# Start-up and attention-phase scheduling: order of transposes, copies, queries and exponentials, queue of the first expert's weight loads, and an early Exp activation

A Trainium2 kernel in raw Bass, reviewed for correctness before it was run.

## The reference

~~~python
import numpy as np
import jax
import jax.numpy as jnp
def _softmax(x, axis=-1):
    return jax.nn.softmax(x, axis=axis)
def _gelu(x):
    return jax.nn.gelu(x, approximate=True)
def _silu(x):
    return jax.nn.silu(x)
def _sigmoid(x):
    return jax.nn.sigmoid(x)
def _layernorm(x, axis=-1, eps=1e-05):
    m = jnp.mean(x, axis=axis, keepdims=True)
    v = jnp.var(x, axis=axis, keepdims=True)
    return (x - m) / jnp.sqrt(v + eps)
def _scatter_add(tgt, idx, src, axis=0):
    return tgt.at[idx].add(src)
def _segment_sum(src, seg, n):
    return jax.ops.segment_sum(src, seg, n)
kernel_name = 'mk_cond_resid_d2_seqx_r4_89a3e4'
def setup_inputs(seed: int=0):
    np.random.seed(seed)
    _w = jnp.asarray
    def _rec_inputs():
        import jax
        import jax.numpy as jnp
        _rk = jax.random.key(seed)
        x = 7.22e-05 + 1 * jax.random.normal(jax.random.fold_in(_rk, 1), (8, 256, 256), jnp.float32)
        _lenS = 256 - jax.random.randint(jax.random.fold_in(_rk, 7), (8,), 0, max(1, 256 // 4) + 1, jnp.int32)
        _lenS2 = 256 - jax.random.randint(jax.random.fold_in(_rk, 8), (8,), 0, max(1, 256 // 4) + 1, jnp.int32)
        fside_BxSxS_0 = 4.13588e-05 + 0.999923 * jax.random.normal(jax.random.fold_in(_rk, 11), (8, 256, 256), jnp.float32)
        itok_B_0_5 = jax.random.randint(jax.random.fold_in(_rk, 12), (8,), 0, 6, jnp.int32)
        fside_Bx8_0 = jax.random.uniform(jax.random.fold_in(_rk, 13), (8, 8), jnp.float32, 0.0, 0.556406)
        condB_sharedgateprob = jax.random.uniform(jax.random.fold_in(_rk, 14), (8,), jnp.float32, 0.0, 0.794948)
        return (x, fside_BxSxS_0, itok_B_0_5, fside_Bx8_0, condB_sharedgateprob)
    x, fside_BxSxS_0, itok_B_0_5, fside_Bx8_0, condB_sharedgateprob = _rec_inputs()
    def _L0_cond_setup():
        import jax, jax.numpy as jnp
        import numpy as np
        B, S, D = (8, 256, 256)
        NUM_STAGES = 6
        key = jax.random.key(seed)
        k1, k2, k3, k4, k5 = jax.random.split(key, 5)
        return {'query': jax.random.normal(k1, (B, S, D), dtype=jnp.float32), 'key': jax.random.normal(k2, (B, S, D), dtype=jnp.float32), 'value': jax.random.normal(k3, (B, S, D), dtype=jnp.float32), 'braak_embed': jax.random.normal(k4, (NUM_STAGES, D), dtype=jnp.float32), 'braak_stages': jax.random.randint(k5, (B,), 0, NUM_STAGES, dtype=jnp.int64)}
    _L0_cond_all = _L0_cond_setup()
    _L0_cond_in = {k: v for k, v in _L0_cond_all.items() if k in ('braak_embed',)}
    del _L0_cond_all
    def _L1_cond_setup():
        import jax, jax.numpy as jnp
        import numpy as np
        E, B, S, D, F = (8, 2, 256, 256, 1024)
        key = jax.random.key(seed)
        ks = jax.random.split(key, 9)
        sc_d = 1.0 / np.sqrt(D)
        sc_f = 1.0 / np.sqrt(F)
        hidden_states = jax.random.normal(ks[0], (B, S, D), dtype=jnp.float32)
        gating_probs = jax.nn.softmax(jax.random.normal(ks[1], (B, E), dtype=jnp.float32), axis=-1)
        shared_gate_prob = jax.nn.sigmoid(jax.random.normal(ks[2], (B, 1), dtype=jnp.float32))
        Wg = jax.random.normal(ks[3], (E, D, F), dtype=jnp.float32) * sc_d
        Wu = jax.random.normal(ks[4], (E, D, F), dtype=jnp.float32) * sc_d
        Wd = jax.random.normal(ks[5], (E, F, D), dtype=jnp.float32) * sc_f
        Sg = jax.random.normal(ks[6], (D, F), dtype=jnp.float32) * sc_d
        Su = jax.random.normal(ks[7], (D, F), dtype=jnp.float32) * sc_d
        Sd = jax.random.normal(ks[8], (F, D), dtype=jnp.float32) * sc_f
        return {'hidden_states': hidden_states, 'gating_probs': gating_probs, 'shared_gate_prob': shared_gate_prob, 'Wg': Wg, 'Wu': Wu, 'Wd': Wd, 'Sg': Sg, 'Su': Su, 'Sd': Sd}
    _L1_cond_all = _L1_cond_setup()
    _L1_cond_in = {k: v for k, v in _L1_cond_all.items() if k in ('Wg', 'Wu', 'Wd', 'Sg', 'Su', 'Sd')}
    del _L1_cond_all
    return {'x': x, 'fside_BxSxS_0': fside_BxSxS_0, 'itok_B_0_5': itok_B_0_5, 'fside_Bx8_0': fside_Bx8_0, 'condB_sharedgateprob': condB_sharedgateprob, 'L0_cond_braak_embed': _L0_cond_in['braak_embed'], 'L1_cond_Wg': _L1_cond_in['Wg'], 'L1_cond_Wu': _L1_cond_in['Wu'], 'L1_cond_Wd': _L1_cond_in['Wd'], 'L1_cond_Sg': _L1_cond_in['Sg'], 'L1_cond_Su': _L1_cond_in['Su'], 'L1_cond_Sd': _L1_cond_in['Sd']}
def reference(x, fside_BxSxS_0, itok_B_0_5, fside_Bx8_0, condB_sharedgateprob, L0_cond_braak_embed, L1_cond_Wg, L1_cond_Wu, L1_cond_Wd, L1_cond_Sg, L1_cond_Su, L1_cond_Sd):
    import jax
    import jax.numpy as jnp
    def _L0_cond_ref(query, key, value, braak_embed, braak_stages):
        import jax, jax.numpy as jnp
        import numpy as np
        B, S, D = (8, 256, 256)
        NUM_STAGES = 6
        bias = braak_embed[braak_stages][..., None]
        q = query + bias
        attn = jnp.einsum('bsd,btd->bst', q, key)
        attn = jax.nn.softmax(attn, axis=-1)
        return jnp.einsum('bst,btd->bsd', attn, value)
    def _L1_cond_ref(hidden_states, gating_probs, shared_gate_prob, Wg, Wu, Wd, Sg, Su, Sd):
        import jax, jax.numpy as jnp
        import numpy as np
        E, B, S, D, F = (8, 2, 256, 256, 1024)
        h = hidden_states
        g = jnp.einsum('bsd,edf->ebsf', h, Wg)
        u = jnp.einsum('bsd,edf->ebsf', h, Wu)
        expert_outs = jnp.einsum('ebsf,efd->ebsd', jax.nn.silu(g) * u, Wd)
        expert_output = jnp.einsum('be,ebsd->bsd', gating_probs, expert_outs)
        shared = jnp.einsum('bsf,fd->bsd', jax.nn.silu(h @ Sg) * (h @ Su), Sd)
        sg = shared_gate_prob[:, :, None]
        return (1.0 - sg) * expert_output + sg * shared
    x = x + _L0_cond_ref(x, fside_BxSxS_0, fside_BxSxS_0, L0_cond_braak_embed, itok_B_0_5)
    x = x + _L1_cond_ref(x, fside_Bx8_0, condB_sharedgateprob[:, None], L1_cond_Wg, L1_cond_Wu, L1_cond_Wd, L1_cond_Sg, L1_cond_Su, L1_cond_Sd)
    return x
_drawn_inputs = setup_inputs
def setup_inputs(seed=0):
    import zlib
    import numpy as np
    out = dict(_drawn_inputs(seed))
    spreads = {}
    factors = {}
    for name, (base, spread) in spreads.items():
        noise = np.random.default_rng([zlib.crc32(name.encode()), seed]).standard_normal(out[name].shape)
        drawn = base * np.exp(spread * noise) if base else spread * noise
        out[name] = jnp.asarray(drawn.astype(out[name].dtype))
    for name, factor in factors.items():
        out[name] = (out[name] * factor).astype(out[name].dtype)
    return out
~~~

## The kernel before

This version passed the check below.

~~~python
from contextlib import ExitStack
import concourse.bass as bass
from concourse import mybir
P = 128
F32 = mybir.dt.float32
F32R = mybir.dt.float32r
I32 = mybir.dt.int32
ALU = mybir.AluOpType
ACT = mybir.ActivationFunctionType
AX_X = mybir.AxisListType.X
def build(nc, x, key, stage, gating, shared_gate, embed, wg, wu, wd, sg, su, sd, out):
    B, S, D = x.shape
    E, _, F = wg.shape
    STAGES = embed.shape[0]
    DT = D // P
    ST = S // P
    FT = F // P
    BLK = 512
    BPB = BLK // S
    NB = B * S // BLK
    STEPS = NB * FT
    LAG = 2
    LAST = STEPS - FT
    assert D == 2 * P and S == 2 * P and NB == 4 and FT == 8 and B % 2 == 0
    with ExitStack() as ctx:
        def sb(name, shape, dt=F32):
            return ctx.enter_context(nc.sbuf_tensor(name, shape, dt))
        def sem(name):
            return ctx.enter_context(nc.semaphore(name))
        ident = sb("ident", [P, P])
        xn = [sb(f"xn{i}", [P, ST, D]) for i in range(2)]
        kn = [sb(f"kn{i}", [P, ST, D]) for i in range(2)]
        vn = [sb(f"vn{i}", [P, ST, D]) for i in range(2)]
        bias = sb("bias", [P, B, S])
        stage_sb = sb("stage_sb", [1, B], I32)
        qT = [sb(f"qT{i}", [P, DT, S]) for i in range(2)]
        kT = [sb(f"kT{i}", [P, DT, S]) for i in range(2)]
        probs = [sb(f"probs{i}", [P, ST, S]) for i in range(2)]
        probsT = sb("probsT", [P, ST, S])
        row_max = sb("row_max", [P, 2, ST])
        neg_max = sb("neg_max", [P, 2, ST])
        row_sum = sb("row_sum", [P, 2, ST])
        row_inv = sb("row_inv", [P, 2, ST])
        acc = sb("acc", [P, DT, B * S])
        x1hi = sb("x1hi", [P, DT, B * S], F32R)
        x1lo = sb("x1lo", [P, DT, B * S], F32R)
        gate_bc = sb("gate_bc", [P, B * E])
        shared_bc = sb("shared_bc", [P, B])
        unshared = sb("unshared", [P, B])
        coef = sb("coef", [P, (E + 1) * B])
        up_in = sb("up_in", [P, 2 * DT, F])
        down_in = sb("down_in", [P, FT, D])
        up_hi = sb("up_hi", [P, 2 * DT, F], F32R)
        up_lo = sb("up_lo", [P, 2 * DT, F], F32R)
        down_hi = sb("down_hi", [P, FT, D], F32R)
        down_lo = sb("down_lo", [P, FT, D], F32R)
        silu = [sb(f"silu{i}", [P, BLK]) for i in range(2)]
        h = [sb(f"h{i}", [P, BLK]) for i in range(2)]
        h_hi = [sb(f"h_hi{i}", [P, BLK], F32R) for i in range(2)]
        h_lo = [sb(f"h_lo{i}", [P, BLK], F32R) for i in range(2)]
        y = [sb(f"y{i}", [P, 2, D]) for i in range(2 * NB)]
        bank = [ctx.enter_context(nc.psum_tensor(f"bank{i}", [P, 512], F32)) for i in range(8)]
        xT_ps, g_ps = bank[0:2], bank[0:2]
        kT_ps, u_ps = bank[2:4], bank[2:4]
        s_ps, probsT_ps, attn_ps = bank[4:6], bank[6], bank[7]
        down_ps = [bank[4:6], bank[6:8]]
        out_ps = [down_ps[n % 2] for n in range(NB - 1)] + [g_ps]
        ident_zeroed = sem("ident_zeroed")
        ident_ready = sem("ident_ready")
        stage_loaded = sem("stage_loaded")
        first_bias_loaded = [sem(f"first_bias_loaded{i}") for i in range(2)]
        bias_loaded = sem("bias_loaded")
        x_loaded = [sem(f"x_loaded{i}") for i in range(2)]
        k_loaded = [sem(f"k_loaded{i}") for i in range(2)]
        v_loaded = [sem(f"v_loaded{i}") for i in range(2)]
        gates_loaded = sem("gates_loaded")
        unshared_ready = sem("unshared_ready")
        coef_ready = sem("coef_ready")
        xT_done = sem("xT_done")
        kT_done = sem("kT_done")
        xT_copied = sem("xT_copied")
        kT_copied = sem("kT_copied")
        q_ready = sem("q_ready")
        scores_done = sem("scores_done")
        max_ready = sem("max_ready")
        neg_ready = sem("neg_ready")
        exp_done = sem("exp_done")
        inv_ready = sem("inv_ready")
        probs_ready = sem("probs_ready")
        probsT_done = sem("probsT_done")
        probsT_copied = sem("probsT_copied")
        attn_done = sem("attn_done")
        x1_ready = sem("x1_ready")
        x1hi_ready = sem("x1hi_ready")
        x1lo_ready = sem("x1lo_ready")
        w_loaded = sem("w_loaded")
        w_hi_ready = sem("w_hi_ready")
        w_ready = sem("w_ready")
        g_done = sem("g_done")
        u_done = sem("u_done")
        silu_done = sem("silu_done")
        h_done = sem("h_done")
        h_hi_ready = sem("h_hi_ready")
        h_ready = sem("h_ready")
        down_done = sem("down_done")
        down_free = sem("down_free")
        out_T_done = sem("out_T_done")
        y_ready = sem("y_ready")
        y_stored = sem("y_stored")
        UP_LOADS = 3 * 16
        def cols(b, n=1):
            return bass.ds(b * S, n * S)
        def w_tile(up, down, f):
            return up[:, :, bass.ds(f * P, P)], down[:, bass.ds(f, 1), :]
        block = ctx.enter_context(nc.Block())
        @block.sync
        def _(sp):
            def load_rows(dst, src, b, loaded):
                sp.dma_start(dst, src[bass.ds(b, 1)].rearrange("o (t p) d -> p (o t) d", p=P)).then_inc(loaded, 16)
            load_rows(xn[0][:, :, :], x, 0, x_loaded[0])
            load_rows(kn[0][:, :, :], key, 0, k_loaded[0])
            load_rows(xn[1][:, :, :], x, 1, x_loaded[1])
            load_rows(kn[1][:, :, :], key, 1, k_loaded[1])
            sp.wait_ge(stage_loaded, 16)
            for b in range(B):
                row = sp.value_load(stage_sb[0:1, b:b + 1], min_val=0, max_val=STAGES - 1)
                sp.dma_start(bias[:, b, :], embed[bass.ds(row, 1), :].partition_broadcast(P)).then_inc(
                    first_bias_loaded[b] if b < 2 else bias_loaded, 16)
                if b < 2:
                    load_rows(vn[b][:, :, :], key, b, v_loaded[b])
            sp.dma_start(gate_bc[:, :], gating.rearrange("(o b) e -> o (b e)", o=1).partition_broadcast(P)).then_inc(gates_loaded, 16)
            sp.dma_start(shared_bc[:, :], shared_gate.rearrange("(o b) -> o b", o=1).partition_broadcast(P)).then_inc(gates_loaded, 16)
            def load_xk(b, slot):
                sp.wait_ge(xT_done, b - 1)
                load_rows(xn[slot][:, :, :], x, b, x_loaded[slot])
                sp.wait_ge(kT_done, b - 1)
                load_rows(kn[slot][:, :, :], key, b, k_loaded[slot])
            def load_v(b, slot):
                sp.wait_ge(attn_done, b - 1)
                load_rows(vn[slot][:, :, :], key, b, v_loaded[slot])
            load_xk(2, 0)
            load_xk(3, 1)
            with sp.Fori(2, B - 3, 2) as b:
                for i in range(2):
                    load_xk(b + (i + 2), i)
                    load_v(b + i, i)
            load_v(B - 2, 0)
            load_v(B - 1, 1)
            def load_expert(g_src, u_src, d_src, e):
                sp.wait_ge(w_ready, e * FT)
                sp.dma_start(up_in[:, 0:DT, :], g_src).then_inc(w_loaded, 16)
                sp.dma_start(up_in[:, DT:2 * DT, :], u_src).then_inc(w_loaded, 16)
                sp.dma_start(down_in[:, :, :], d_src).then_inc(w_loaded, 16)
            with sp.Fori(1, E) as e:
                load_expert(wg[bass.ds(e, 1)].rearrange("o (t p) f -> p (o t) f", p=P),
                            wu[bass.ds(e, 1)].rearrange("o (t p) f -> p (o t) f", p=P),
                            wd[bass.ds(e, 1)].rearrange("o (t p) d -> p (o t) d", p=P), e)
            load_expert(sg.rearrange("(t p) f -> p t f", p=P), su.rearrange("(t p) f -> p t f", p=P),
                        sd.rearrange("(t p) d -> p t d", p=P), E)
            rows = out.rearrange("b s d -> (b s) d").rearrange("(n t p) d -> n p t d", t=2, p=P)
            for n in range(2 * NB):
                sp.wait_ge(y_ready, n + 1)
                sp.dma_start(rows[n], y[n][:, :, :]).then_inc(y_stored, 16)
            sp.wait_ge(y_stored, 2 * NB * 16)
        @block.tensor
        def _(pe):
            def transpose_xk(b, slot):
                pe.wait_ge(x_loaded[slot], 16 * (b // 2) + 16)
                for d in range(DT):
                    for t in range(ST):
                        last = pe.transpose(xT_ps[slot][:, d * S + t * P:d * S + (t + 1) * P],
                                            xn[slot][:, t, d * P:(d + 1) * P], ident[:, :])
                last.then_inc(xT_done, 1)
                pe.wait_ge(k_loaded[slot], 16 * (b // 2) + 16)
                for d in range(DT):
                    for t in range(ST):
                        last = pe.transpose(kT_ps[slot][:, d * S + t * P:d * S + (t + 1) * P],
                                            kn[slot][:, t, d * P:(d + 1) * P], ident[:, :])
                last.then_inc(kT_done, 1)
            def scores(b, slot):
                pe.wait_ge(q_ready, b + 1)
                pe.wait_ge(kT_copied, b + 1)
                for t in range(ST):
                    for d in range(DT):
                        last = pe.matmul(s_ps[slot][:, t * S:(t + 1) * S], qT[slot][:, d, t * P:(t + 1) * P],
                                         kT[slot][:, d, :], start=(d == 0), stop=(d == DT - 1))
                last.then_inc(scores_done, 1)
            def transpose_probs(b, slot):
                pe.wait_ge(probs_ready, b + 1)
                for k in range(ST):
                    for t in range(ST):
                        last = pe.transpose(probsT_ps[:, k * S + t * P:k * S + (t + 1) * P],
                                            probs[slot][:, t, k * P:(k + 1) * P], ident[:, :])
                last.then_inc(probsT_done, 1)
            def attend(b, slot):
                pe.wait_ge(v_loaded[slot], 16 * (b // 2) + 16)
                pe.wait_ge(probsT_copied, b + 1)
                if not (isinstance(b, int) and b == 0):
                    pe.wait_ge(x1_ready, b)
                for d in range(DT):
                    for k in range(ST):
                        last = pe.matmul(attn_ps[:, d * S:(d + 1) * S], vn[slot][:, k, d * P:(d + 1) * P],
                                         probsT[:, k, :], start=(k == 0), stop=(k == ST - 1))
                last.then_inc(attn_done, 1)
            def up(j):
                n, f = j // FT % NB, j % FT
                for ps, at, done in ((g_ps, 0, g_done), (u_ps, DT, u_done)):
                    for d in range(DT):
                        for k, (w, a) in enumerate(((up_hi, x1lo), (up_hi, x1hi), (up_lo, x1hi))):
                            last = pe.matmul(ps[j % 2][:, :], w[:, at + d, f * P:(f + 1) * P],
                                             a[:, d, n * BLK:(n + 1) * BLK],
                                             start=(d == 0 and k == 0), stop=(d == DT - 1 and k == 2))
                    last.then_inc(done, 1)
            def down(j):
                n, f = j // FT % NB, j % FT
                for d in range(DT):
                    for k, (w, a) in enumerate(((down_hi, h_lo), (down_hi, h_hi), (down_lo, h_hi))):
                        last = pe.matmul(down_ps[n % 2][d][:, :], w[:, f, d * P:(d + 1) * P], a[j % 2][:, :],
                                         start=(f == 0 and k == 0), stop=(f == FT - 1 and k == 2))
                last.then_inc(down_done, 1)
            def expert_steps(e, last):
                for j in range(STEPS):
                    a = j + LAG
                    if a < STEPS or not last:
                        pe.wait_ge(h_done, e * STEPS + a - 1)
                        if a < FT:
                            pe.wait_ge(w_ready, e * FT + a + 1)
                        if a >= STEPS:
                            pe.wait_ge(w_ready, e * FT + FT + a - STEPS + 1)
                        if a % FT == 0:
                            pe.wait_ge(x1lo_ready, BPB * (a // FT % NB + 1))
                        up(a)
                    pe.wait_ge(h_ready, e * STEPS + j + 1)
                    if j % FT == 0:
                        pe.wait_ge(down_free, e * B + BPB * (j // FT + 1))
                        if last and j // FT >= 2:
                            pe.wait_ge(y_ready, 2 * (j // FT - 1))
                    down(j)
                    if last and j >= FT and j % FT == LAG:
                        transpose_out(j // FT - 1)
                if last:
                    transpose_out(NB - 1)
            def transpose_out(n):
                for half in range(2):
                    pe.wait_ge(down_free, E * B + BPB * (n + 2) + half + 1)
                    for t in range(2):
                        for d in range(DT):
                            c = n * BLK + (2 * half + t) * P
                            last = pe.transpose(out_ps[n][half][:, t * D + d * P:t * D + (d + 1) * P],
                                                acc[:, d, c:c + P], ident[:, :])
                    last.then_inc(out_T_done, 1)
            pe.wait_ge(ident_ready, 1)
            transpose_xk(0, 0)
            scores(0, 0)
            transpose_xk(1, 1)
            with pe.Fori(1, B - 2, 2) as b:
                for i in range(2):
                    slot = (1 + i) % 2
                    transpose_probs(b + (i - 1), 1 - slot)
                    scores(b + i, slot)
                    transpose_xk(b + (i + 1), 1 - slot)
                    attend(b + (i - 1), 1 - slot)
            transpose_probs(B - 2, 0)
            scores(B - 1, 1)
            attend(B - 2, 0)
            pe.wait_ge(w_ready, 1)
            pe.wait_ge(x1lo_ready, BPB)
            up(0)
            transpose_probs(B - 1, 1)
            pe.wait_ge(w_ready, 2)
            up(1)
            attend(B - 1, 1)
            with pe.Fori(0, E) as e:
                expert_steps(e, False)
            expert_steps(E, True)
        @block.scalar
        def _(act):
            act.dma_start(stage_sb[:, :], stage.rearrange("(o b) -> o b", o=1)).then_inc(stage_loaded, 16)
            act.wait_ge(k_loaded[0], 16)
            act.dma_start(up_in[:, 0:DT, :], wg[0].rearrange("(t p) f -> p t f", p=P)).then_inc(w_loaded, 16)
            act.dma_start(up_in[:, DT:2 * DT, :], wu[0].rearrange("(t p) f -> p t f", p=P)).then_inc(w_loaded, 16)
            act.dma_start(down_in[:, :, :], wd[0].rearrange("(t p) d -> p t d", p=P)).then_inc(w_loaded, 16)
            def copy_x(b, slot):
                act.wait_ge(xT_done, b + 1)
                act.copy(acc[:, :, cols(b)], xT_ps[slot][:, :].rearrange("p (d s) -> p d s", d=DT)).then_inc(xT_copied, 1)
            def copy_k(b, slot):
                act.wait_ge(kT_done, b + 1)
                act.copy(kT[slot][:, :, :], kT_ps[slot][:, :].rearrange("p (d s) -> p d s", d=DT)).then_inc(kT_copied, 1)
            def exponentials(b, slot):
                act.wait_ge(neg_ready, b + 1)
                for t in range(ST):
                    last = act.activation(probs[slot][:, t, :], s_ps[slot][:, t * S:(t + 1) * S], ACT.Exp,
                                          bias=neg_max[:, slot, t:t + 1], accum_out=row_sum[:, slot, t:t + 1])
                last.then_inc(exp_done, 1)
            def copy_probsT(b):
                act.wait_ge(probsT_done, b + 1)
                act.copy(probsT[:, :, :], probsT_ps[:, :].rearrange("p (k s) -> p k s", k=ST)).then_inc(probsT_copied, 1)
            def x1_high(b):
                act.wait_ge(x1_ready, b + 1)
                act.copy(x1hi[:, :, cols(b)], acc[:, :, cols(b)]).then_inc(x1hi_ready, 1)
            def gate(t, j):
                act.wait_ge(g_done, t + 1)
                act.activation(silu[j % 2][:, :], g_ps[j % 2][:, :], ACT.Silu).then_inc(silu_done, 1)
            def weights_high(f):
                (up_s, down_s), (up_d, down_d) = w_tile(up_in, down_in, f), w_tile(up_hi, down_hi, f)
                act.copy(up_d, up_s)
                act.copy(down_d, down_s).then_inc(w_hi_ready, 1)
            copy_x(0, 0)
            copy_k(0, 0)
            copy_x(1, 1)
            exponentials(0, 0)
            copy_k(1, 1)
            act.wait_ge(w_loaded, UP_LOADS)
            with act.Fori(1, B - 2, 2) as b:
                for i in range(2):
                    slot = (1 + i) % 2
                    copy_probsT(b + (i - 1))
                    copy_x(b + (i + 1), 1 - slot)
                    exponentials(b + i, slot)
                    copy_k(b + (i + 1), 1 - slot)
                    weights_high(b + (i - 1))
                    x1_high(b + (i - 1))
            copy_probsT(B - 2)
            weights_high(FT - 2)
            exponentials(B - 1, 1)
            x1_high(B - 2)
            copy_probsT(B - 1)
            gate(0, 0)
            weights_high(FT - 1)
            gate(1, 1)
            x1_high(B - 1)
            with act.Fori(0, E) as e:
                for j in range(STEPS):
                    gate(e * STEPS + j + LAG, j + LAG)
                    if j == LAST:
                        act.wait_ge(w_loaded, (e + 2) * UP_LOADS)
                    if j >= LAST:
                        act.wait_ge(down_done, e * STEPS + j + 1)
                        weights_high(j - LAST)
            for j in range(STEPS):
                if j + LAG < STEPS:
                    gate(E * STEPS + j + LAG, j + LAG)
                if j > FT and j % FT == LAG:
                    n = j // FT - 1
                    for half in range(2):
                        act.wait_ge(out_T_done, 2 * n + half + 1)
                        act.copy(y[2 * n + half][:, :, :],
                                 out_ps[n][half][:, :].rearrange("p (t d) -> p t d", t=2)).then_inc(y_ready, 1)
            for half in range(2):
                act.wait_ge(out_T_done, 2 * NB - 1 + half)
                act.copy(y[2 * NB - 2 + half][:, :, :],
                         out_ps[NB - 1][half][:, :].rearrange("p (t d) -> p t d", t=2)).then_inc(y_ready, 1)
        @block.vector
        def _(dve):
            def queries(b, slot):
                dve.wait_ge(xT_copied, b + 1)
                if isinstance(b, int):
                    dve.wait_ge(first_bias_loaded[b], 16)
                else:
                    dve.wait_ge(bias_loaded, 16 * (B - 2))
                dve.tensor_tensor(qT[slot][:, :, :], acc[:, :, cols(b)],
                                  bias[:, bass.ds(b, 1), :].broadcast_to([P, DT, S]), ALU.add).then_inc(q_ready, 1)
            def maxima(b, slot):
                dve.wait_ge(scores_done, b + 1)
                dve.tensor_reduce(row_max[:, slot, :], s_ps[slot][:, :].rearrange("p (t s) -> p t s", t=ST),
                                  AX_X, ALU.max).then_inc(max_ready, 1)
                dve.wait_ge(max_ready, b + 1)
                dve.tensor_scalar(neg_max[:, slot, :], row_max[:, slot, :], -1.0, None, ALU.mult).then_inc(neg_ready, 1)
            def normalise(b, slot):
                dve.wait_ge(exp_done, b + 1)
                dve.reciprocal(row_inv[:, slot, :], row_sum[:, slot, :]).then_inc(inv_ready, 1)
                dve.wait_ge(inv_ready, b + 1)
                for t in range(ST):
                    last = dve.tensor_scalar(probs[slot][:, t, :], probs[slot][:, t, :],
                                             row_inv[:, slot, t:t + 1], None, ALU.mult)
                last.then_inc(probs_ready, 1)
            def residual(b):
                dve.wait_ge(attn_done, b + 1)
                return dve.tensor_tensor(acc[:, :, cols(b)], attn_ps[:, :].rearrange("p (d s) -> p d s", d=DT),
                                         acc[:, :, cols(b)], ALU.add).then_inc(x1_ready, 1)
            def x1_low(b):
                dve.wait_ge(x1hi_ready, b + 1)
                dve.tensor_tensor(x1lo[:, :, cols(b)], acc[:, :, cols(b)], x1hi[:, :, cols(b)].bitcast(F32),
                                  ALU.subtract).then_inc(x1lo_ready, 1)
            def hidden(t, j):
                dve.wait_ge(silu_done, t + 1)
                dve.wait_ge(u_done, t + 1)
                dve.tensor_tensor(h[j % 2][:, :], u_ps[j % 2][:, :], silu[j % 2][:, :], ALU.mult).then_inc(h_done, 1)
                dve.wait_ge(h_done, t + 1)
                if j >= LAG:
                    dve.wait_ge(down_done, t - 1)
                dve.tensor_copy(h_hi[j % 2][:, :], h[j % 2][:, :]).then_inc(h_hi_ready, 1)
                dve.wait_ge(h_hi_ready, t + 1)
                dve.tensor_tensor(h_lo[j % 2][:, :], h[j % 2][:, :], h_hi[j % 2][:, :].bitcast(F32),
                                  ALU.subtract).then_inc(h_ready, 1)
            def take_block(e, n):
                dve.wait_ge(down_done, e * STEPS + (n + 1) * FT)
                for i in range(BPB):
                    b = BPB * n + i
                    for d in range(DT):
                        last = dve.scalar_tensor_tensor(acc[:, d, b * S:(b + 1) * S], down_ps[n % 2][d][:, i * S:(i + 1) * S],
                                                        coef[:, bass.ds(e * B + b, 1)], acc[:, d, b * S:(b + 1) * S],
                                                        ALU.mult, ALU.add)
                    last.then_inc(down_free, 1)
            def weights_low(e, f):
                dve.wait_ge(w_hi_ready, e * FT + f + 1)
                up_s, down_s = w_tile(up_in, down_in, f)
                up_h, down_h = w_tile(up_hi, down_hi, f)
                up_l, down_l = w_tile(up_lo, down_lo, f)
                dve.tensor_tensor(up_l, up_s, up_h.bitcast(F32), ALU.subtract)
                dve.tensor_tensor(down_l, down_s, down_h.bitcast(F32), ALU.subtract).then_inc(w_ready, 1)
            queries(0, 0)
            maxima(0, 0)
            queries(1, 1)
            normalise(0, 0)
            with dve.Fori(1, B - 2, 2) as b:
                for i in range(2):
                    slot = (1 + i) % 2
                    maxima(b + i, slot)
                    queries(b + (i + 1), 1 - slot)
                    normalise(b + i, slot)
                    residual(b + (i - 1))
                    weights_low(0, b + (i - 1))
                    x1_low(b + (i - 1))
            maxima(B - 1, 1)
            weights_low(0, FT - 2)
            normalise(B - 1, 1)
            residual(B - 2)
            x1_low(B - 2)
            hidden(0, 0)
            residual(B - 1)
            dve.wait_ge(x1_ready, B)
            dve.tensor_copy(row_max[:, 0, :], row_max[:, 1, :]).then_inc(down_free, 2 * BPB)
            weights_low(0, FT - 1)
            x1_low(B - 1)
            hidden(1, 1)
            dve.wait_ge(coef_ready, 2)
            with dve.Fori(0, E) as e:
                for j in range(STEPS):
                    hidden(e * STEPS + j + LAG, j + LAG)
                    if j >= LAST:
                        weights_low(e + 1, j - LAST)
                    if j % FT == FT - 1:
                        take_block(e, j // FT)
            for j in range(STEPS):
                if j + LAG < STEPS:
                    hidden(E * STEPS + j + LAG, j + LAG)
                if j % FT == FT - 1:
                    take_block(E, j // FT)
        @block.gpsimd
        def _(pool):
            pool.memset(ident[:, :], 0.0).then_inc(ident_zeroed, 1)
            pool.wait_ge(ident_zeroed, 1)
            pool.affine_select(out=ident[:, :], in_=ident[:, :], compare_op=ALU.not_equal, fill=1.0, base=0,
                               pattern=[[-1, P]], channel_multiplier=1).then_inc(ident_ready, 1)
            pool.wait_ge(gates_loaded, 32)
            pool.tensor_scalar(unshared[:, :], shared_bc[:, :], -1.0, 1.0, ALU.mult, ALU.add).then_inc(unshared_ready, 1)
            pool.tensor_copy(coef[:, E * B:(E + 1) * B], shared_bc[:, :]).then_inc(coef_ready, 1)
            pool.wait_ge(unshared_ready, 1)
            pool.tensor_tensor(coef[:, 0:E * B].rearrange("p (e b) -> p e b", e=E),
                               gate_bc[:, :].rearrange("p (b e) -> p e b", b=B),
                               unshared[:, :].rearrange("p (o b) -> p o b", o=1).broadcast_to([P, E, B]),
                               ALU.mult).then_inc(coef_ready, 1)
_INS = ["x", "fside_BxSxS_0", "itok_B_0_5", "fside_Bx8_0", "condB_sharedgateprob", "L0_cond_braak_embed",
        "L1_cond_Wg", "L1_cond_Wu", "L1_cond_Wd", "L1_cond_Sg", "L1_cond_Su", "L1_cond_Sd"]
def kernel(**inputs):
    import numpy as np
    import concourse.bacc as bacc
    from concourse.bass_utils import run_bass_kernel_spmd
    nc = bacc.Bacc("TRN2", target_bir_lowering=False, num_devices=1)
    arrays, args = {}, []
    for name in _INS:
        a = np.ascontiguousarray(inputs[name])
        arrays[f"in_{name}"] = a
        args.append(nc.dram_tensor(f"in_{name}", a.shape, mybir.dt.from_np(a.dtype), kind="ExternalInput").ap())
    out = nc.dram_tensor("out", inputs["x"].shape, F32, kind="ExternalOutput").ap()
    build(nc, *args, out)
    r = run_bass_kernel_spmd(nc, [arrays], core_ids=[0])
    return r.results[0]["out"]
~~~

## The change

The change shortens the attention phase by reordering independent work. The second batch is transposed, copied and turned into queries before the first batch's softmax starts, and inside the loop the Scalar engine runs the exponentials before the next batch's x copy. Expert 0's weight loads move from the Scalar queue to the Sync queue behind the first four x/key loads, so that they no longer compete with the inputs the first scores need. A one-column Exp on the identity matrix brings the activation table in while the input DMAs are still running.

~~~diff
--- before.py
+++ after.py
@@ -31,8 +31,9 @@
         xn = [sb(f"xn{i}", [P, ST, D]) for i in range(2)]
         kn = [sb(f"kn{i}", [P, ST, D]) for i in range(2)]
         vn = [sb(f"vn{i}", [P, ST, D]) for i in range(2)]
         bias = sb("bias", [P, B, S])
+        table_probe = sb("table_probe", [P, 1])
         stage_sb = sb("stage_sb", [1, B], I32)
         qT = [sb(f"qT{i}", [P, DT, S]) for i in range(2)]
         kT = [sb(f"kT{i}", [P, DT, S]) for i in range(2)]
         probs = [sb(f"probs{i}", [P, ST, S]) for i in range(2)]
@@ -137,27 +138,30 @@
                 load_rows(kn[slot][:, :, :], key, b, k_loaded[slot])
             def load_v(b, slot):
                 sp.wait_ge(attn_done, b - 1)
                 load_rows(vn[slot][:, :, :], key, b, v_loaded[slot])
+            def load_expert(g_src, u_src, d_src):
+                sp.dma_start(up_in[:, 0:DT, :], g_src).then_inc(w_loaded, 16)
+                sp.dma_start(up_in[:, DT:2 * DT, :], u_src).then_inc(w_loaded, 16)
+                sp.dma_start(down_in[:, :, :], d_src).then_inc(w_loaded, 16)
             load_xk(2, 0)
             load_xk(3, 1)
+            load_expert(wg[0].rearrange("(t p) f -> p t f", p=P), wu[0].rearrange("(t p) f -> p t f", p=P),
+                        wd[0].rearrange("(t p) d -> p t d", p=P))
             with sp.Fori(2, B - 3, 2) as b:
                 for i in range(2):
                     load_xk(b + (i + 2), i)
                     load_v(b + i, i)
             load_v(B - 2, 0)
             load_v(B - 1, 1)
-            def load_expert(g_src, u_src, d_src, e):
+            with sp.Fori(1, E) as e:
                 sp.wait_ge(w_ready, e * FT)
-                sp.dma_start(up_in[:, 0:DT, :], g_src).then_inc(w_loaded, 16)
-                sp.dma_start(up_in[:, DT:2 * DT, :], u_src).then_inc(w_loaded, 16)
-                sp.dma_start(down_in[:, :, :], d_src).then_inc(w_loaded, 16)
-            with sp.Fori(1, E) as e:
                 load_expert(wg[bass.ds(e, 1)].rearrange("o (t p) f -> p (o t) f", p=P),
                             wu[bass.ds(e, 1)].rearrange("o (t p) f -> p (o t) f", p=P),
-                            wd[bass.ds(e, 1)].rearrange("o (t p) d -> p (o t) d", p=P), e)
+                            wd[bass.ds(e, 1)].rearrange("o (t p) d -> p (o t) d", p=P))
+            sp.wait_ge(w_ready, E * FT)
             load_expert(sg.rearrange("(t p) f -> p t f", p=P), su.rearrange("(t p) f -> p t f", p=P),
-                        sd.rearrange("(t p) d -> p t d", p=P), E)
+                        sd.rearrange("(t p) d -> p t d", p=P))
             rows = out.rearrange("b s d -> (b s) d").rearrange("(n t p) d -> n p t d", t=2, p=P)
             for n in range(2 * NB):
                 sp.wait_ge(y_ready, n + 1)
                 sp.dma_start(rows[n], y[n][:, :, :]).then_inc(y_stored, 16)
@@ -250,10 +254,10 @@
                                                 acc[:, d, c:c + P], ident[:, :])
                     last.then_inc(out_T_done, 1)
             pe.wait_ge(ident_ready, 1)
             transpose_xk(0, 0)
+            transpose_xk(1, 1)
             scores(0, 0)
-            transpose_xk(1, 1)
             with pe.Fori(1, B - 2, 2) as b:
                 for i in range(2):
                     slot = (1 + i) % 2
                     transpose_probs(b + (i - 1), 1 - slot)
@@ -275,12 +279,10 @@
             expert_steps(E, True)
         @block.scalar
         def _(act):
             act.dma_start(stage_sb[:, :], stage.rearrange("(o b) -> o b", o=1)).then_inc(stage_loaded, 16)
-            act.wait_ge(k_loaded[0], 16)
-            act.dma_start(up_in[:, 0:DT, :], wg[0].rearrange("(t p) f -> p t f", p=P)).then_inc(w_loaded, 16)
-            act.dma_start(up_in[:, DT:2 * DT, :], wu[0].rearrange("(t p) f -> p t f", p=P)).then_inc(w_loaded, 16)
-            act.dma_start(down_in[:, :, :], wd[0].rearrange("(t p) d -> p t d", p=P)).then_inc(w_loaded, 16)
+            act.wait_ge(ident_ready, 1)
+            act.activation(table_probe[:, :], ident[:, 0:1], ACT.Exp)
             def copy_x(b, slot):
                 act.wait_ge(xT_done, b + 1)
                 act.copy(acc[:, :, cols(b)], xT_ps[slot][:, :].rearrange("p (d s) -> p d s", d=DT)).then_inc(xT_copied, 1)
             def copy_k(b, slot):
@@ -307,17 +309,17 @@
                 act.copy(down_d, down_s).then_inc(w_hi_ready, 1)
             copy_x(0, 0)
             copy_k(0, 0)
             copy_x(1, 1)
+            copy_k(1, 1)
             exponentials(0, 0)
-            copy_k(1, 1)
             act.wait_ge(w_loaded, UP_LOADS)
             with act.Fori(1, B - 2, 2) as b:
                 for i in range(2):
                     slot = (1 + i) % 2
                     copy_probsT(b + (i - 1))
+                    exponentials(b + i, slot)
                     copy_x(b + (i + 1), 1 - slot)
-                    exponentials(b + i, slot)
                     copy_k(b + (i + 1), 1 - slot)
                     weights_high(b + (i - 1))
                     x1_high(b + (i - 1))
             copy_probsT(B - 2)
@@ -409,10 +411,10 @@
                 up_l, down_l = w_tile(up_lo, down_lo, f)
                 dve.tensor_tensor(up_l, up_s, up_h.bitcast(F32), ALU.subtract)
                 dve.tensor_tensor(down_l, down_s, down_h.bitcast(F32), ALU.subtract).then_inc(w_ready, 1)
             queries(0, 0)
+            queries(1, 1)
             maxima(0, 0)
-            queries(1, 1)
             normalise(0, 0)
             with dve.Fori(1, B - 2, 2) as b:
                 for i in range(2):
                     slot = (1 + i) % 2
~~~

## The check

The check is the build for the chip, then a run in the instruction-level simulator with its race detector on. The run must end, and the outputs must be finite and agree with the reference within bounds. The ways it can end:

A. it passes
B. a data race: two accesses to the same memory (SBUF, PSUM or DRAM) that nothing orders, a PSUM bank conflict among them
C. a semaphore race: a wait that different increments can meet, or an increment or clear that is not ordered with a wait and can change what the wait sees
D. deadlock or hang: instructions wait on each other for ever, whether the build finds the cycle, the simulator stops, or the run times out
E. NaN or inf turns up in an output or on the way
F. wrong values: finite, but they differ from the reference by more than the check allows
G. a read of memory that was never written or still holds another tile's data, or an access out of bounds
H. the build refuses the kernel: no space, an operand or instruction that the hardware rules do not allow, or a check of the builder such as low-precision accumulation
I. the chip stops the program with an error

## The review, before the run

Write m for the batch in a loop trip; m runs 1..6 (`Fori(1, B - 2, 2)` with two bodies).

**Deadlock.** This is the first risk of a reorder.
- Prologue: PE runs `transpose_xk(0)`, `transpose_xk(1)`, `scores(0)`. The second transpose waits only for `x_loaded[1]` and `k_loaded[1]` at 16, which SP issues with no prior wait.
- ACT's `copy_k(1, 1)` needs `kT_done >= 2`, which now comes before `scores(0)`. DVE's `queries(1, 1)` needs `xT_copied >= 2` and `first_bias_loaded[1]`. Neither depends on a softmax result.
- Loop: `exponentials(m)` needs `neg_ready >= m+1`, hence `maxima(m)`, the first DVE step of the trip, hence `scores(m)`. That needs `q_ready >= m+1` and `kT_copied >= m+1`, both from the previous trip or the prologue. It does not need `copy_x(m+1)`.
- `queries(m+1)` then waits for the later `copy_x(m+1)`, and `normalise(m)` follows. No cycle.
- SP: `load_xk(3, 1)` waits for two transposes, both now unconditional. The expert-0 load has no further wait. ACT's `act.wait_ge(w_loaded, UP_LOADS)` needs 48, and three DMAs give 48.

**PSUM reuse.**
- Banks 0–3: `transpose_xk(m+1)` overwrites the slot of m-1. `scores(m)` precedes it on PE and waits `q_ready >= m+1` (so `xT_copied >= m+1`) and `kT_copied >= m+1`; both old copies are done. The first overwrite is batch 2, after `scores(1)` has seen counts of 2. The prologue transposes use different slots.
- Banks 4–5: ACT reads `s_ps` only after `neg_ready`, so after DVE's maximum. `scores(m+2)` writes it again after `transpose_probs(m+1)`, which lies behind `exp_done` for batches m and m+1.
- Banks 6–7: `attend` still waits `probsT_copied` and `x1_ready`; unchanged.

**SBUF reuse.**
- `probs[slot]`: `exponentials(m)` still follows `copy_probsT(m-1)`, whose `probsT_done >= m` covers `transpose_probs(m-2)`.
- `kT[slot]`: `copy_k(m+1)` waits for a transpose that PE issues after `scores(m-1)`. `kT[1]` has no earlier use at `copy_k(1, 1)`.
- `qT[slot]`: `queries(m+1)` stays behind `maxima(m)`, so `scores(m-1)` has finished. `qT[1]` in the prologue is fresh.
- `acc`: `copy_x(m+1)` touches other columns than `residual(m-1)` and `x1_low(m-1)`.
- `xn`/`kn`: reload waits `xT_done`/`kT_done >= b-1`, which covers the transposes of b-2.

**Weights and semaphore counts.**
- `up_in`/`down_in` get their first write from SP. ACT reads after `w_loaded >= 48`, and DVE reads after `w_hi_ready`.
- Expert e's reload keeps `sp.wait_ge(w_ready, e * FT)`, now in the loop body. The shared expert keeps `sp.wait_ge(w_ready, E * FT)`. The next increments of `w_loaded` therefore cannot meet the 48 wait early; `(e + 2) * UP_LOADS` still matches.
- `q_ready`, `kT_copied` and `xT_done` can now run one ahead of some waits. Each has a single in-order producer, so `wait_ge` stays sound.
- Removing `act.wait_ge(k_loaded[0], 16)` loses no data dependence; it only delayed weight traffic.

**The new activation.** It waits `ident_ready`, raised by the `affine_select` that completes `ident`. Nothing writes `ident` later, and nobody else touches `table_probe`. Inputs are 0 or 1, so the results are finite. The default bias form is already used by the Silu call.

**Space and numerics.** Tensors sum to about 187 KiB per partition against roughly 208 KiB usable, the figure in the Trainium skill's "SBUF — State Buffer" page; the probe adds 4 bytes of data. Its size could shift later tensors, still by a multiple of the fp32 element size. Arithmetic and accumulation order are unchanged.

Least trusted place: the loop's swap of `exponentials(b + i, slot)` and `copy_x`, since it alters which ACT step gates DVE. The dependence chain above closes it.

A 93%, B 2%, C 1%, D 2%, E 0.3%, F 0.5%, G 0.4%, H 0.6%, I 0.2%.

Forecast: A.

## The result

The version passed the check.

## Which parts matter

Each of these was run through the same check:

- the change without its part at lines 149 to 255 (from `def load_expert(g_src, u_src, d_src, e):`) of the kernel before: passed the check
- the change without its part at lines 279 to 282 (from `act.wait_ge(k_loaded[0], 16)`) of the kernel before: failed with a data race ("RaceCondition: Single-core race (core 0) / WRITE(up_in) without proper synchronization with prior op WRITE(up_in) that updates w_loaded to 16, but this WRITE only waited on w_loaded >= 0. Both are SDMA packets (numbered per (queue, engine) ring, over the whole run, in the order their producers registered them): prior is packets on HWDGE queue of Activation (qActDynamicHW) engines 0,1,2,3,4,5,6,7,8,9,10,11,12,13,14,15 (#1 on engine 0); current is packets on HWDGE queue of SP (qSPDynamicHW) engines 0,1,2,3,4,5,6,7,8,9,10,11,12,13,14,15 (#20 on engine 0): d")

## Why

The version passed, and the arguments below follow the code. The two part-runs decide two points.

**One writer for the expert-0 tiles.** `up_in` and `down_in` must be filled once per expert. Leaving out the ACT part, lines 279 to 282, kept the old ACT loads beside the new SP loads and dropped the early Exp. The check then reported a data race on `up_in`: the SP write "only waited on w_loaded >= 0", while the prior write came from the Activation queue. The removal of the ACT loads and the new `load_expert(wg[0]...` on SP are therefore one change. Two sets would also bring 96 to `w_loaded` for expert 0 where `UP_LOADS` is 48, so later waits would pass one expert early (not run alone).

**Counts on `w_loaded`.** Expert 0 gives 48, the loop over e = 1..7 brings it to 384, and the shared expert to 432. ACT waits for 48 and then `(e + 2) * UP_LOADS`, which is 96 to 432. Each reload stays behind `sp.wait_ge(w_ready, e * FT)` or `sp.wait_ge(w_ready, E * FT)`, so no reload adds to the count before the previous tiles have been read. Dropping either wait when it moved out of `load_expert` would have let SP overwrite tiles still in use (not run).

**Where the expert-0 load stands on SP.** It comes before `sp.Fori(2, B - 3, 2)`. ACT stands at `act.wait_ge(w_loaded, UP_LOADS)` ahead of its loop, whose first step is `copy_probsT(0)`. Suppose the load stood after the SP loop. In trip b = 2, `load_v(2, 0)` waits for `attn_done` 1. `attend(0)` on PE needs `probsT_copied` 1, which `copy_probsT(0)` raises. ACT would be waiting ahead of it for a load that SP issues only after `load_v`. That would be a deadlock (not run).

**Exponentials ahead of `copy_x` in the ACT loop.** In the trip for m, ACT now waits for `neg_ready` m+1 before it can raise `xT_copied` to m+2. DVE still runs `maxima(m)` before `queries(m+1)`, so the negated maximum does not wait for the copy. Had the DVE loop been swapped as its prologue was, `queries(m+1)` would wait for `copy_x(m+1)`, which stands behind `exponentials(m)`, which waits for a `maxima(m)` standing behind `queries(m+1)`. That is a cycle (not run). The prologue swap is sound because ACT runs `copy_x(1, 1)` ahead of `exponentials(0, 0)`.

**PSUM and SBUF reuse.** The early `transpose_xk(1, 1)` writes banks 1 and 3, and `scores(0, 0)` writes bank 4. In the loop, `scores(m)` waits for `q_ready` and `kT_copied` m+1 before `transpose_xk(m+1)` reuses the slot of m-1, so both old copies are done. `queries(m+1)` follows `maxima(m)`, which waits for `scores(m)`, so the old `qT` slot is free.

**The early Exp.** `act.wait_ge(ident_ready, 1)` orders its read after the `affine_select`, and nothing reads `table_probe`. Without that wait the read could meet the GpSimd writes to `ident` (not run).

**What the runs do not settle.** Leaving out lines 149 to 255 restores the old `load_expert` and the old PE prologue order, and it passes. Neither is needed for correctness. The ACT and DVE swaps were not left out in any run shown, the Exp was not tested without the load change, and no timing is shown.

## On a chip

The pass does not show whether the early Exp or the moved loads save time: the Trainium skill's "ScalarE: Activation LUTs" page says the compiler back end places table loads and that each set switch costs about 2.7 µs, but no table placement or timing is shown. Agreement between the simulator's float32r arithmetic and a chip's also rests on nothing shown.

## The review in hindsight

The forecast was right. The deciding step was the loop argument: `exponentials(m)` needs `maxima(m)`, "the first DVE step of the trip", and "does not need `copy_x(m+1)`". That closes the swap that the review trusted least.

Two more steps decided a point: the SP step under Deadlock counted three DMAs to 48, and the weights paragraph checked that both `w_ready` waits survived the move out of `load_expert`. The ACT part-run shows that the old ACT loads, left beside the SP loads with no wait between them, race; the review had SP as the first writer of both tiles.

One argument was shorter than it could be. The review says the expert-0 load "has no further wait", but does not say that it must precede `load_v(2, 0)` in the SP loop, because that step depends on ACT progress beyond the `w_loaded` wait. The conclusion stands.

## What to carry to other kernels

When a load moves from one engine's queue to another, treat the removal and the addition as one edit: the run that kept both sets of loads failed with a race on `up_in`. Recount the shared semaphore over all loads and check that every reuse wait moved along with its DMA. When steps are swapped on one engine, follow each wait to its producer and confirm that the producer does not stand behind something the swapped step now delays.
